# A change to a kernel

A Trainium2 kernel in raw Bass. Each change is traced through the code before it is run; then its result is given, and at the end why.

## The kernel

This version passes the check below. Parts that the changes do not touch are left out, as marked.

~~~python
from contextlib import ExitStack, contextmanager
import concourse.bass as bass
from concourse import mybir
ALU = mybir.AluOpType
ACT = mybir.ActivationFunctionType
F32 = mybir.dt.float32
BF16 = mybir.dt.bfloat16
I32 = mybir.dt.int32
U32 = mybir.dt.uint32
P = 128
EPS = 1e-5
NODES = 12500
C = 256
CG = C // P
NODE_TILES = -(-NODES // P)
NODES_PAD = NODE_TILES * P
EDGES = 200000
EDGE_TILES = -(-EDGES // P)
STEPS = EDGE_TILES + NODE_TILES - 1
STEP_CHUNKS = -(-STEPS // P)
EDGE_ROWS = STEP_CHUNKS * P
RING = 20
HALF = RING // 2
SUM_BANKS = 4
LEAD = 4
ROUNDS = STEPS // RING
assert ROUNDS * RING == STEPS and RING % SUM_BANKS == 0 and RING % LEAD == 0
# ... lines 28 to 33 stand in the diff
PAIRS = 2 * NODES_PAD
FFN_TILES = PAIRS // P + EXPERTS
FFN_UNROLL = 4
assert FFN_TILES % FFN_UNROLL == 0
FFN_LIST = FFN_TILES + 8
TABLE_TILES = EXPERTS * NODE_TILES + 16
TABLE_ROWS = TABLE_TILES * P
OUT_ROWS = NODES_PAD + P
def gate(eng, sem, value, passed):
    eng.wait_ge(sem, value)
    eng.sem_inc(passed, 1)
@contextmanager
def phase(nc, name):
    held = []
    def semaphore(n):
        held.append(nc.alloc_semaphore(name=f"{name}_{n}"))
        return held[-1]
    with ExitStack() as ctx:
        yield (lambda n, shape, dt: ctx.enter_context(nc.sbuf_tensor(f"{name}_{n}", shape, dt)),
               lambda n, shape, dt: ctx.enter_context(nc.psum_tensor(f"{name}_{n}", shape, dt)),
# ... lines 54 to 56 left out
def plan_steps(nc, d, t):
    with phase(nc, "pl") as (sb, ps, sem, ctx):
# ... lines 59 to 78 left out
        count = ps("count", [P, 512], F32)
        turned = ps("turned", [P, 4, 512], F32)
        s_in = sem("in")
        s_iota = sem("iota")
        s_chain = sem("chain")
# ... lines 84 to 91 left out
        s_turned = sem("turned")
        s_out = sem("out")
        s_ident = sem("ident")
# ... lines 95 to 99 left out
        block = ctx.enter_context(nc.Block())
        @block.sync
        def _(sp):
            with nc.allow_non_contiguous_dma(reason="one word of each row, 1664 in all"):
                sp.dma_start(last_dst[:], d["dst"].rearrange("(c p) e -> p c e", p=P)[:, :, P - 1]).then_inc(s_in, 16)
            with nc.allow_non_contiguous_dma(reason="256 words, one for each channel"):
                sp.dma_start(t["gamma"][:], d["gamma"].rearrange("(k p) -> p k", p=P)).then_inc(s_columns, 16)
                sp.dma_start(t["beta"][:], d["beta"].rearrange("(k p) -> p k", p=P)).then_inc(s_columns, 16)
            sp.wait_ge(s_node, 1)
            with nc.allow_non_contiguous_dma(reason="1664 words"):
                sp.dma_start(d["step_list"].rearrange("(c p) -> p c", p=P), step_node_i[:]).then_inc(s_list, 16)
            sp.wait_ge(s_list, 16)
            sp.dma_start(t["step_nodes"][0:1, :], d["step_list"].rearrange("(a n) -> a n", a=1)).then_inc(s_row, 16)
            sp.wait_ge(s_mask, 2)
            sp.dma_start(d["table"].rearrange("(p b) w -> p b w", p=P), t["pad_slots"][:]).then_inc(s_table, 16)
            sp.wait_ge(s_pad, 1)
            sp.dma_start(d["tokens"][NODES_PAD:OUT_ROWS, :], t["zeros"][:]).then_inc(s_table, 16)
            sp.dma_start(d["out"][NODES_PAD:OUT_ROWS, :], t["zeros"][:]).then_inc(s_table, 16)
            sp.wait_ge(s_row, 16)
            sp.wait_ge(s_table, 48)
            sp.wait_ge(s_columns, 32)
        @block.gpsimd
        def _(pool):
            pool.iota(tile_no_i[:], [[P, K]], base=1, channel_multiplier=1).then_inc(s_iota, 1)
            pool.iota(step_row_i[:], [[1, K * P]], base=0, channel_multiplier=0).then_inc(s_iota, 1)
            pool.memset(t["ident"][:], 0.0).then_inc(s_ident, 1)
# ... lines 126 to 145 left out
        def _(dve):
# ... lines 147 to 158 left out
            link(dve.tensor_tensor(entry[:], block_of_last[:], tile_no[:], ALU.add))
# ... lines 160 to 165 left out
            link(dve.tensor_scalar(step_no[:], tile_no[:], -1.0, None, ALU.add))
# ... lines 167 to 170 left out
            link(dve.tensor_tensor(step_node[:], step_no[:], step_tile[:], ALU.subtract))
            link(dve.tensor_scalar(step_node[:], step_node[:], float(P), None, ALU.mult))
# ... lines 173 to 176 left out
            for c in range(K):
                dve.tensor_scalar(f_dst[:, c, :], g_dst[:, c, :], step_node[:, c:c + 1], None,
                                  ALU.subtract).then_inc(s_float[1], 1)
            for g, (a, c0, c1) in enumerate(groups):
                dve.wait_ge(s_turned, g + 1)
                dest = (t["edge_src"], t["edge_dst"], t["edge_w"])[a]
                dve.tensor_copy(dest[:, c0 * P:c1 * P], turned[:, g % 4, 0:(c1 - c0) * P]).then_inc(s_out, 1)
        @block.tensor
        def _(pe):
            pe.wait_ge(s_entered, 1 + K)
            for c in range(K):
                for k in range(K):
                    last = pe.matmul(count[:, c:c + 1], entered[:, k, c * P:(c + 1) * P], ones_bf[:],
                                     start=(k == 0), stop=(k == K - 1))
            last.then_inc(s_count, 1)
            pe.wait_ge(s_ident, 2)
            for g, (a, c0, c1) in enumerate(groups):
                if g == 0:
                    pe.wait_ge(s_float[0], 1)
                if c0 == 0 and a == 1:
                    pe.wait_ge(s_float[1], K)
                if c0 == 0 and a == 2:
                    pe.wait_ge(s_rows[2], 16 * K)
                if g >= 4:
                    pe.wait_ge(s_out, g - 3)
                rows = (f_src, f_dst, g_ew)[a]
                for c in range(c0, c1):
                    last = pe.transpose(turned[:, g % 4, (c - c0) * P:(c - c0 + 1) * P], rows[:, c, :], t["ident"][:])
# ... lines 205 to 313 stand in the diff
        indices = sb("indices", [P, 2, HALF], I32)
        onehot = sb("onehot", [P, LEAD, P], F32)
        partial = ps("partial", [P, SUM_BANKS, 512], F32)
        s_message = [sem(f"s_message{k}") for k in range(RING)]
        s_index = sem("s_index")
        s_onehot = sem("s_onehot")
        s_multiplied = sem("s_multiplied")
        s_added = sem("s_added")
        s_zero = sem("s_zero")
        passed = sem("passed")
        sums = t["sums"]
        block = ctx.enter_context(nc.Block())
        @block.scalar
        def _(act):
            with act.Fori(0, ROUNDS) as i:
                for half in range(2):
                    first = i * RING + half * HALF
                    gate(act, s_multiplied, first + HALF, passed)
                    act.activation(indices[:, half, :], t["edge_src"][:, bass.ds(first, HALF)],
                                   ACT.Copy).then_inc(s_index, 1)
        @block.gpsimd
        def _(pool):
            with pool.Fori(0, ROUNDS) as i:
                for k in range(RING):
                    if k % HALF == 0:
                        gate(pool, s_index, i * 2 + k // HALF + 1, passed)
                    pool.indirect_dma_start(messages[:, k, :], None, source,
                                            bass.IndirectOffsetOnAxis(ap=indices[:, k // HALF, k % HALF:k % HALF + 1],
                                                                      axis=0)).then_inc(s_message[k], 16)
        @block.tensor
        def _(pe):
            pe.sem_inc(s_multiplied, RING)
            with pe.Fori(0, ROUNDS) as i:
                for k in range(RING):
                    n = i * RING + k
                    pe.wait_ge(s_onehot, n + 1)
                    pe.wait_ge(s_added, n + 1)
                    pe.wait_ge(s_message[k], i * 16 + 16)
                    for g in range(CG):
                        last = pe.matmul(partial[:, k % SUM_BANKS, g * P:(g + 1) * P],
                                         messages[:, k, g * P:(g + 1) * P], onehot[:, k % LEAD, :],
                                         start=True, stop=True)
                    last.then_inc(s_multiplied, 1)
        @block.vector
        def _(dve):
            def build(slot, step):
                return dve.tensor_scalar(onehot[:, slot, :], t["iota"][:], t["edge_dst"][:, bass.ds(step, 1)],
                                         t["edge_w"][:, bass.ds(step, 1)], ALU.is_equal, ALU.mult)
            dve.sem_inc(s_added, SUM_BANKS)
# ... lines 363 to 367 left out
            with dve.Fori(0, ROUNDS) as i:
                for k in range(RING):
# ... lines 370 to 376 left out
                    dve.tensor_tensor(where, where, partial[:, k % SUM_BANKS, 0:C].rearrange("p (g n) -> p g n", g=CG),
                                      ALU.add).then_inc(s_added, 1)
                    build(k % LEAD, n + LEAD).then_inc(s_onehot, 1)
def normalize_sums(nc, d, t, layer):
    with phase(nc, layer + "_ns") as (sb, ps, sem, ctx):
        U = 2
# ... lines 383 to 387 left out
        stats = sb("stats", [P, CG, CHUNKS + 1, 6], F32)
        moments = sb("moments", [P, CG, 2], F32)
        scale = sb("scale", [P, CG], F32)
        shift = sb("shift", [P, CG], F32)
        product = sb("product", [P, CG], F32)
        z = ps("z", [P, U * CG, 512], F32)
        s_w = sem("s_w")
        s_z = sem("s_z")
        s_biased = sem("s_biased")
        s_stats = sem("s_stats")
        s_var = sem("s_var")
        s_rstd = sem("s_rstd")
# ... lines 400 to 402 left out
        passed = sem("passed")
        block = ctx.enter_context(nc.Block())
# ... lines 405 to 410 left out
        def _(sp):
            sp.dma_start(w2[:], d[layer + "_w2"].rearrange("(k p) c -> p k c", p=P)).then_inc(s_w, 16)
            with nc.allow_non_contiguous_dma(reason="256 words, one for each channel"):
                sp.dma_start(b2[:], d[layer + "_b2"].rearrange("(k p) -> p k", p=P)).then_inc(s_w, 16)
                for n, bn in enumerate((layer, {"c1": "bn1", "c2": "bn2"}[layer])):
                    sp.dma_start(gains[:, n, :], d[bn + "_g"].rearrange("(k p) -> p k", p=P)).then_inc(s_w, 16)
                    sp.dma_start(shifts[:, n, :], d[bn + "_b"].rearrange("(k p) -> p k", p=P)).then_inc(s_w, 16)
            sp.wait_ge(s_w, 96)
        @block.tensor
        def _(pe):
            pe.wait_ge(s_w, 96)
            def product_of(chunk, u, col, cols):
                pe.wait_ge(s_biased, (chunk + 1) * CG)
                for co in range(CG):
                    for k in range(CG):
                        last = pe.matmul(z[:, u * CG + co, 0:cols], w2[:, k, co * P:(co + 1) * P],
                                         sums[:, k, bass.ds(col, cols)], start=(k == 0), stop=(k == CG - 1))
                last.then_inc(s_z, 1)
            over_chunks(pe, product_of)
        @block.scalar
        def _(act):
            act.preload_act_table(ACT.Relu)
            act.sem_inc(s_biased, U * CG)
            act.wait_ge(s_w, 96)
            def add_bias(chunk, u, col, cols):
                gate(act, s_z, chunk + 1, passed)
                for co in range(CG):
                    act.activation(sums[:, co, bass.ds(col, cols)], z[:, u * CG + co, 0:cols], ACT.Identity,
                                   bias=b2[:, co:co + 1]).then_inc(s_biased, 1)
            def first_norm(chunk, u, col, cols):
                for co in range(CG):
                    v = sums[:, co, bass.ds(col, cols)]
                    act.activation(v, v, ACT.Relu, bias=shift[:, co:co + 1],
                                   scale=scale[:, co:co + 1]).then_inc(s_relu, 1)
            over_chunks(act, add_bias)
            act.wait_ge(s_first, 1)
            over_chunks(act, first_norm)
        @block.gpsimd
        def _(pool):
            for n in range(2):
                pool.wait_ge(s_var, n + 1)
                for co in range(CG):
                    pool.tensor_tensor(moments[:, co, 1:2], moments[:, co, 1:2], t["minus_half"][:],
                                       ALU.pow).then_inc(s_rstd, 1)
        @block.vector
        def _(dve):
# ... lines 457 to 461 left out
            def statistics(ready, counted_from):
                def of_chunk(chunk, u, col, cols):
                    for co in range(CG):
                        gate(dve, ready, chunk * CG + (counted_from + co + 1), passed)
                        dve.bn_stats(stats[:, co, bass.ds(chunk, 1), :].rearrange("p a s -> p (a s)"),
                                     sums[:, co, bass.ds(col, cols)]).then_inc(s_stats, 1)
                return of_chunk
            def coefficients(which, to_scale, to_shift):
# ... lines 470 to 472 left out
                dve.tensor_scalar(moments[:, :, 1], moments[:, :, 1], EPS, None, ALU.add).then_inc(s_var, 1)
                dve.wait_ge(s_rstd, (which + 1) * CG)
# ... lines 475 to 478 left out
            dve.wait_ge(s_w, 96)
            coefficients(0, scale[:], shift[:]).then_inc(s_first, 1)
            over_chunks(dve, statistics(s_relu, 0))
            coefficients(1, t["bn_scale"][:], t["bn_shift"][:])
def project_hidden(nc, d, t):
    with phase(nc, "ph") as (sb, ps, sem, ctx):
        U = 2
        TILES = 4
        a = sb("a", [P, U, CG, COLS], F32)
        biased = sb("biased", [P, U, TILES, C], F32)
        h = sb("h", [P, U, TILES, C], F32)
        w1 = sb("w1", [P, CG, C], F32)
        b1 = sb("b1", [P, C], F32)
        product = ps("product", [P, TILES, 512], F32)
        s_w = sem("s_w")
        s_a = sem("s_a")
        s_product = sem("s_product")
        s_biased = sem("s_biased")
        s_h = sem("s_h")
        s_stored = [sem(f"s_stored{u}") for u in range(U)]
        passed = sem("passed")
        h_view = d["h2"].rearrange("(n p) c -> p n c", p=P)
        LAST = NODE_TILES - CHUNKS * TILES
        block = ctx.enter_context(nc.Block())
# ... lines 503 to 508 left out
        def _(sp):
            sp.dma_start(w1[:], d["c2_w1"].rearrange("(k p) c -> p k c", p=P)).then_inc(s_w, 16)
            sp.dma_start(b1[:], d["c2_b1"].partition_broadcast(P)).then_inc(s_w, 16)
            for u in range(U):
                sp.sem_inc(s_stored[u], 16)
            def store(i, chunk, u, tiles):
                sp.wait_ge(s_h, (chunk + 1) * TILES if tiles == TILES else CHUNKS * TILES + LAST)
                sp.dma_start(h_view[:, bass.ds(chunk * TILES, tiles), :], h[:, u, 0:tiles, :]
                             ).then_inc(s_stored[u], 16)
            over_chunks(sp, store)
            sp.wait_ge(s_stored[0], 16 * (CHUNKS // U + 2))
            sp.wait_ge(s_stored[1], 16 * (CHUNKS // U + 1))
            sp.wait_ge(s_w, 32)
        @block.scalar
        def _(act):
            act.preload_act_table(ACT.Relu)
            def norm(i, chunk, u, tiles):
                gate(act, s_product, (chunk + 1) * TILES, passed)
                for k in range(CG):
                    act.activation(a[:, u, k, 0:tiles * P], t["sums"][:, k, bass.ds(chunk * COLS, tiles * P)],
                                   ACT.Relu, bias=t["bn_shift"][:, k:k + 1],
                                   scale=t["bn_scale"][:, k:k + 1]).then_inc(s_a, 1)
            over_chunks(act, norm)
        @block.tensor
        def _(pe):
            pe.wait_ge(s_w, 32)
            pe.sem_inc(s_product, U * TILES)
            def multiply(i, chunk, u, tiles):
                for j in range(tiles):
                    n = chunk * TILES + j
                    if j == 0:
                        pe.wait_ge(s_a, (chunk + 1) * CG)
                    pe.wait_ge(s_biased, n + 1)
                    for k in range(CG):
                        last = pe.matmul(product[:, j, 0:C], a[:, u, k, j * P:(j + 1) * P], w1[:, k, :],
                                         start=(k == 0), stop=(k == CG - 1))
                    last.then_inc(s_product, 1)
            over_chunks(pe, multiply)
        @block.vector
        def _(dve):
            dve.wait_ge(s_w, 32)
            dve.sem_inc(s_biased, TILES)
            def bias(i, chunk, u, tiles):
                for j in range(tiles):
                    n = chunk * TILES + j
                    dve.wait_ge(s_product, U * TILES + n + 1)
                    if j == 0:
                        dve.wait_ge(s_stored[u], i * 16 + 16)
                    dve.tensor_tensor(biased[:, u, j, :], product[:, j, 0:C], b1[:], ALU.add).then_inc(s_biased, 1)
            over_chunks(dve, bias)
        @block.gpsimd
        def _(pool):
            def relu(i, chunk, u, tiles):
                for j in range(tiles):
                    gate(pool, s_biased, TILES + chunk * TILES + j + 1, passed)
                    if j == 0:
# ... lines 565 to 573 stand in the diff
        x = sb("x", [P, 2, G, C], F32)
        y = sb("y", [P, 2, CG, P], F32)
        residual = sb("residual", [P, G, C], F32)
        x1 = sb("x1", [P, G, C], F32)
        l1 = sb("l1", [P, G, C], F32)
        tokens = sb("tokens", [P, G, C], F32)
        affine = sb("affine", [P, 2, CG, P], F32)
        stats = sb("stats", [P, G, 6], F32)
        moments = sb("moments", [P, 2, G, 2], F32)
        down = sb("down", [P, 2, G], F32)
        wr = sb("wr", [P, CG, E], F32)
        br = sb("br", [P, G, E], F32)
        minus_half = sb("minus_half", [P, G], F32)
        logits = sb("logits", [P, G, E], F32)
        top = sb("top", [P, G, E], F32)
        which = sb("which", [P, G, E], U32)
        which_f = sb("which_f", [P, G, E], F32)
# ... lines 591 to 606 left out
        ps_y = ps("ps_y", [P, 2, 512], F32)
        ps_t = ps("ps_t", [P, 2, 512], F32)
        ps_l = ps("ps_l", [P, 512], F32)
        ps_c = ps("ps_c", [P, 512], F32)
        s_w = sem("s_w")
        s_const = sem("s_const")
        s_const2 = sem("s_const2")
        s_x = [sem("s_x_in0"), sem("s_x_in1")]
        s_y = sem("s_y")
        s_turned = sem("s_turned")
# ... lines 617 to 619 left out
        s_x1 = sem("s_x1")
        s_x1_stored = sem("s_x1_stored")
        s_stat = sem("s_stat")
        s_aggr = sem("s_aggr")
        s_var = sem("s_var")
        s_rstd = sem("s_rstd")
# ... lines 626 to 639 left out
        passed = sem("passed")
        x_view = d["x"].rearrange("(n p) c -> p n c", p=P)
        out_view = d["out"].rearrange("(n p) c -> p n c", p=P)
        token_view = d["tokens"].rearrange("(n p) c -> p n c", p=P)
        block = ctx.enter_context(nc.Block())
# ... lines 645 to 649 left out
        def _(sp):
            sp.dma_start(wr[:], d["wr"].rearrange("(k p) e -> p k e", p=P)).then_inc(s_w, 16)
            for g in range(G):
                sp.dma_start(br[:, g, :], d["br"].partition_broadcast(P)).then_inc(s_w, 16)
            sp.sem_inc(s_x1, 2 * G)
            sp.sem_inc(s_x1_stored, 16)
            sp.sem_inc(s_token_stored, 16)
            def move(g, u):
                sp.wait_ge(s_x1, (g + 1) * G)
                sp.dma_start(x[:, u, :, :], x_view[:, bass.ds(g * G, G), :]).then_inc(s_x[u], 16)
            def store(g):
                sp.wait_ge(s_x1, 2 * G + (g + 1) * G)
                sp.dma_start(out_view[:, bass.ds(g * G, G), :], x1[:]).then_inc(s_x1_stored, 16)
                sp.wait_ge(s_token, (g + 1) * G)
                sp.dma_start(token_view[:, bass.ds(g * G, G), :], tokens[:]).then_inc(s_token_stored, 16)
# ... lines 665 to 673 left out
            sp.wait_ge(s_x1_stored, 16 * (GROUPS + 1))
            sp.wait_ge(s_token_stored, 16 * (GROUPS + 1))
        @block.scalar
        def _(act):
            act.wait_ge(s_w, 16 * (G + 1))
            def body(i, g, u):
                for j in range(G):
# ... lines 681 to 683 left out
                    for k in range(CG):
                        act.activation(y[:, (u + j) % 2, k, :], t["sums"][:, k, bass.ds(n * P, P)], ACT.Identity,
                                       bias=t["bn_shift"][:, k:k + 1], scale=t["bn_scale"][:, k:k + 1]
                                       ).then_inc(s_y, 1)
                for j in range(G):
                    if j == 0:
                        act.wait_ge(s_down, g * 2 + 1)
                    act.activation(l1[:, j, :], x1[:, j, :], ACT.Identity, bias=down[:, 0, j:j + 1],
                                   scale=moments[:, 0, j, 1:2]).then_inc(s_l1, 1)
                for j in range(G):
# ... lines 694 to 696 left out
                    act.activation(tokens[:, j, :], l1[:, j, :], ACT.Identity, bias=down[:, 1, j:j + 1],
                                   scale=moments[:, 1, j, 1:2]).then_inc(s_token, 1)
# ... lines 699 to 703 left out
            def turn_affine(g, u, j):
                n = g * G + j
                act.wait_ge(s_back, 2 + n + 1)
                for k in range(CG):
                    act.activation(affine[:, (u + j) % 2, k, :], ps_t[:, (u + j) % 2, k * P:(k + 1) * P], ACT.Identity,
                                   bias=t["beta"][:, k:k + 1], scale=t["gamma"][:, k:k + 1]).then_inc(s_affine, 1)
# ... lines 710 to 712 left out
        def _(pe):
# ... lines 714 to 716 left out
            def logit(g, u, j):
                n = g * G + j
                pe.wait_ge(s_affine, (n + 1) * CG)
                for k in range(CG):
                    last = pe.matmul(ps_l[:, j * E:(j + 1) * E], affine[:, (u + j) % 2, k, :], wr[:, k, :],
                                     start=(k == 0), stop=(k == CG - 1))
                last.then_inc(s_logit, 1)
            def body(i, g, u):
                for j in range(G):
# ... lines 726 to 728 left out
                    for k in range(CG):
                        last = pe.transpose(ps_y[:, (u + j) % 2, k * P:(k + 1) * P], y[:, (u + j) % 2, k, :],
                                            t["ident"][:])
                    last.then_inc(s_turned, 1)
                for j in range(G):
# ... lines 734 to 739 left out
                    for k in range(CG):
                        last = pe.transpose(ps_t[:, (u + j) % 2, k * P:(k + 1) * P],
# ... lines 742 to 793 left out
                    dve.tensor_scalar(residual[:, j, :], x[:, u, j, :], t["node_stats"][:, bass.ds(node * 2, 1)],
                                      t["node_stats"][:, bass.ds(node * 2 + 1, 1)], ALU.subtract,
                                      ALU.mult).then_inc(s_res, 1)
# ... lines 797 to 867 left out
LINKS_ROUTE = 15 + 4 * GROUP
def list_tiles(nc, d, t):
    with phase(nc, "lt") as (sb, ps, sem, ctx):
        E, L = EXPERTS, FFN_LIST
# ... lines 872 to 885 left out
        block = ctx.enter_context(nc.Block())
        @block.tensor
        def _(pe):
            pe.matmul(counts_ps[:, 0:E], t["ones"][:], t["chosen_by"][:], start=True, stop=True).then_inc(s_counts, 1)
        @block.gpsimd
        def _(pool):
            pool.iota(tile_i[:], [[1, L]], base=0, channel_multiplier=0).then_inc(s_iota, 1)
# ... lines 893 to 919 left out
ROWS_HELD = 6
# ... lines 921 to 924 left out
def run_experts(nc, d, t):
    with phase(nc, "ffn") as (sb, ps, sem, ctx):
        E = EXPERTS
        w1 = sb("w1", [P, E * CG * HIDDEN], F32)
        w2 = sb("w2", [P, E * HG * C], F32)
        b1 = sb("b1", [P, E * HIDDEN], F32)
# ... lines 931 to 934 left out
        pre = sb("pre", [P, 2, HIDDEN], F32)
        hidden = sb("hidden", [P, 2, HIDDEN], F32)
# ... lines 937 to 944 left out
        s_w = sem("s_w")
# ... lines 946 to 948 left out
        s_xT = sem("s_xT")
        s_one = sem("s_one")
        s_pre = sem("s_pre")
        s_hidden = sem("s_hidden")
# ... lines 953 to 959 left out
        passed = sem("passed")
        block = ctx.enter_context(nc.Block())
# ... lines 962 to 964 left out
        def _(sp):
            sp.dma_start(w1[:].rearrange("p (e k h) -> p e k h", e=E, k=CG),
                         d["w1"].rearrange("e (k p) h -> p e k h", p=P)).then_inc(s_w, 16)
            sp.dma_start(b1[:], d["b1"].rearrange("e h -> (e h)").partition_broadcast(P)).then_inc(s_w, 16)
            sp.dma_start(w2[:].rearrange("p (e k c) -> p e k c", e=E, k=HG),
                         d["w2"].rearrange("e (k p) c -> p e k c", p=P)).then_inc(s_w, 16)
            sp.dma_start(b2[:], d["b2"].rearrange("e c -> (e c)").partition_broadcast(P)).then_inc(s_w, 16)
            def load(tile, k):
                first = sp.value_load(t["tile_slot"][0:1, bass.ds(tile, 1)], min_val=0, max_val=TABLE_ROWS - P)
                sp.dma_start(table[:, k, :], d["table"][bass.ds(first, P), :]).then_inc(s_table[k], 16)
            for k in range(TABLE_AHEAD):
                load(k, k)
            with sp.Fori(0, FFN_ROUNDS) as i:
                for k in range(F):
                    s = i * F + k
                    gate(sp, s_free, s + TABLE_AHEAD + 2, passed)
                    load(s + TABLE_AHEAD, (k + TABLE_AHEAD) % F)
            for k in range(F):
                sp.wait_ge(s_table[k], 16 * (FFN_ROUNDS + (1 if k < TABLE_AHEAD else 0)))
        @block.gpsimd
        def _(pool):
# ... lines 986 to 991 left out
            pool.sem_inc(s_free, TABLES)
            for k in range(GATHER_AHEAD):
                gather(k, 0, k)
            with pool.Fori(0, FFN_ROUNDS) as i:
                for k in range(F):
# ... lines 997 to 1002 left out
                    pool.indirect_dma_start(d["out"], bass.IndirectOffsetOnAxis(ap=table[:, k, 0:1], axis=0),
                                            result[:, k % 2, :], None, compute_op=ALU.add).then_inc(s_scatter, 16)
# ... lines 1005 to 1008 left out
        def _(pe):
            def turn_rows(s, k, round_):
                pe.wait_ge(s_rows[k % ROWS_HELD], round_ * 16 + 16)
                if not isinstance(s, int) or s > 0:
                    pe.wait_ge(s_xT, s * CG)
                for g in range(CG):
                    last = pe.transpose(ps_x[:, g * P:(g + 1) * P], rows[:, k % ROWS_HELD, g * P:(g + 1) * P],
                                        t["ident"][:])
                last.then_inc(s_xturn, 1)
            def first_product(s, q):
                e = pe.value_load(t["tile_expert"][0:1, bass.ds(s, 1)], min_val=0, max_val=E - 1)
                pe.wait_ge(s_xT, (s + 1) * CG)
                pe.wait_ge(s_pre, s + 1)
                for g in range(CG):
                    last = pe.matmul(ps_1[:, q, :], xT[:, q, g, :],
                                     w1[:, bass.ds(e * (CG * HIDDEN) + g * HIDDEN, HIDDEN)],
                                     start=(g == 0), stop=(g == CG - 1))
                last.then_inc(s_one, 1)
            def turn_hidden(s, q):
                pe.wait_ge(s_hidden, 2 + s + 1)
                for g in range(HG):
                    last = pe.transpose(ps_h[:, q, g * P:(g + 1) * P], hidden[:, q, g * P:(g + 1) * P], t["ident"][:])
                last.then_inc(s_hturn, 1)
            def second_product(s, q):
                e = pe.value_load(t["tile_expert"][0:1, bass.ds(s, 1)], min_val=0, max_val=E - 1)
                pe.wait_ge(s_hT, s + 1)
                pe.wait_ge(s_yb, s + 1)
                for g in range(HG):
                    last = pe.matmul(ps_2[:, q, 0:C], hT[:, q, g * P:(g + 1) * P],
                                     w2[:, bass.ds(e * (HG * C) + g * C, C)], start=(g == 0), stop=(g == HG - 1))
                last.then_inc(s_two, 1)
            pe.wait_ge(s_w, W)
            pe.sem_inc(s_xturn, ROWS_HELD)
            pe.sem_inc(s_one, 2)
            pe.sem_inc(s_two, 2)
            turn_rows(0, 0, 0)
            turn_rows(1, 1, 0)
            first_product(0, 0)
            with pe.Fori(0, FFN_ROUNDS) as i:
                for k in range(F):
                    s = i * F + k
                    turn_hidden(s, k % 2)
                    first_product(s + 1, (k + 1) % 2)
                    turn_rows(s + 2, k + 2, i * 2 + (k + 2) // ROWS_HELD)
                    second_product(s, k % 2)
        @block.scalar
        def _(act):
            act.wait_ge(s_w, W)
            act.sem_inc(s_hidden, 2)
            act.sem_inc(s_result, 2)
            act.preload_act_table(ACT.Gelu)
            def scale_rows(s, q):
                gate(act, s_xturn, ROWS_HELD + s + 1, passed)
                gate(act, s_one, s + 1, passed)
# ... lines 1063 to 1080 stand in the diff
                                   scale=table[:, k, 1:2].bitcast(F32)).then_inc(s_result, 1)
        @block.vector
        def _(dve):
            dve.wait_ge(s_w, W)
            dve.sem_inc(s_pre, 2)
            dve.sem_inc(s_yb, 2)
            def bias_one(s, q):
                e = dve.value_load(t["tile_expert"][0:1, bass.ds(s, 1)], min_val=0, max_val=E - 1)
                gate(dve, s_one, 2 + s + 1, passed)
                gate(dve, s_hidden, s + 1, passed)
                dve.tensor_tensor(pre[:, q, :], ps_1[:, q, :], b1[:, bass.ds(e * HIDDEN, HIDDEN)],
                                  ALU.add).then_inc(s_pre, 1)
            bias_one(0, 0)
            with dve.Fori(0, FFN_ROUNDS) as i:
                for k in range(F):
                    s = i * F + k
                    q = k % 2
                    bias_one(s + 1, (k + 1) % 2)
                    e = dve.value_load(t["tile_expert"][0:1, bass.ds(s, 1)], min_val=0, max_val=E - 1)
                    gate(dve, s_two, 2 + s + 1, passed)
                    gate(dve, s_result, s + 1, passed)
                    dve.tensor_tensor(yb[:, q, :], ps_2[:, q, 0:C], b2[:, bass.ds(e * C, C)],
                                      ALU.add).then_inc(s_yb, 1)
def kernel_program(nc, d):
    with ExitStack() as ctx:
        sb = lambda n, s, dt: ctx.enter_context(nc.sbuf_tensor(n, s, dt))
        t = {
            "ident": sb("ident", [P, P], F32),
            "ones": sb("ones", [P, P], F32),
            "before": sb("before", [P, P], F32),
            "minus_half": sb("minus_half", [P, 1], F32),
            "zeros": sb("zeros", [P, C], F32),
# ... lines 1113 to 1121 left out
            "node_mean": sb("node_mean", [P, 2, 2], F32),
            "node_stats": sb("node_stats", [P, NODE_TILES * 2], F32),
# ... lines 1124 to 1178 left out
~~~

## The check

Each version is built for the chip and then run in the instruction-level simulator with its race detector on. The run must end, and the outputs must be finite and agree with the reference within bounds. A version can fail by a data race, a semaphore race, a deadlock, NaN or inf, wrong values, a read of memory that it has not written, or a refusal by the build. The simulator fills memory that was never written with NaN and refuses most reads of bytes that still belong to an earlier tile.

## Change 1, to the kernel above

~~~diff
--- before.py
+++ after.py
@@ -28,6 +28,9 @@
 COLS = 512
 CHUNKS = NODES // COLS
 REST = NODES - CHUNKS * COLS
+GROUP = 7
+GROUPS = NODE_TILES // GROUP
+assert GROUPS * GROUP == NODE_TILES and GROUPS % 2 == 0
 EXPERTS = 8
 HIDDEN = 512
 HG = HIDDEN // P
@@ -205,109 +208,162 @@
                 last.then_inc(s_turned, 1)
 def project_input(nc, d, t):
     with phase(nc, "pi") as (sb, ps, sem, ctx):
-        U = 2
-        x = sb("x", [P, U, C], F32)
-        stats = sb("stats", [P, U, 6], F32)
-        xn = sb("xn", [P, U, C], F32)
-        xnT = sb("xnT", [P, U, C], F32)
-        hb = sb("hb", [P, U, C], F32)
+        G = GROUP
+        x = sb("x", [P, 2, G, C], F32)
+        stats = sb("stats", [P, G, 6], F32)
+        moments = sb("moments", [P, G, 2], F32)
+        xn = sb("xn", [P, 2, G, C], F32)
+        xnT = sb("xnT", [P, G, C], F32)
+        biased = sb("biased", [P, 2, G, C], F32)
+        h = sb("h", [P, 2, G, C], F32)
         w1 = sb("w1", [P, CG, C], F32)
         b1 = sb("b1", [P, C], F32)
-        psT = ps("psT", [P, U, 512], F32)
-        psH = ps("psH", [P, U, 512], F32)
-        s_w = sem("w")
-        s_x = [sem(f"x{u}") for u in range(U)]
-        s_xn = sem("s_xn")
-        s_T = sem("s_T")
-        s_xT = sem("s_xT")
-        s_H = sem("s_H")
-        s_hb = sem("s_hb")
-        s_h = sem("s_h")
-        s_st = [sem(f"st{u}") for u in range(U)]
+        minus_half = sb("minus_half", [P, G], F32)
+        turned = ps("turned", [P, 3, 512], F32)
+        product = ps("product", [P, 4, 512], F32)
+        s_w = sem("s_w")
+        s_x = [sem("s_x0"), sem("s_x1")]
+        s_stat = sem("s_stat")
+        s_aggr = sem("s_aggr")
         s_var = sem("s_var")
         s_rstd = sem("s_rstd")
-        chain = sem("chain")
+        s_kept = sem("s_kept")
+        s_xn = sem("s_xn")
+        s_turned = sem("s_turned")
+        s_xnT = sem("s_xnT")
+        s_product = sem("s_product")
+        s_biased = sem("s_biased")
+        s_h = sem("s_h")
+        s_stored = [sem("s_stored0"), sem("s_stored1")]
+        s_half = sem("s_half")
         passed = sem("passed")
         x_view = d["x"].rearrange("(n p) c -> p n c", p=P)
         h_view = d["h"].rearrange("(n p) c -> p n c", p=P)
         block = ctx.enter_context(nc.Block())
-        R = NODE_TILES // U
-        LINKS = 2
         @block.sync
         def _(sp):
             sp.dma_start(w1[:], d["c1_w1"].rearrange("(k p) c -> p k c", p=P)).then_inc(s_w, 16)
             sp.dma_start(b1[:], d["c1_b1"].partition_broadcast(P)).then_inc(s_w, 16)
-            sp.sem_inc(s_xn, U)
-            with sp.Fori(0, R) as i:
-                for u in range(U):
-                    sp.wait_ge(s_xn, i * U + u + 1)
-                    sp.dma_start(x[:, u, :], x_view[:, bass.ds(i * U + u, 1), :].rearrange("p a c -> p (a c)")
-                                 ).then_inc(s_x[u], 16)
+            sp.sem_inc(s_xn, 2 * G)
+            with sp.Fori(0, GROUPS // 2) as i:
+                for u in range(2):
+                    sp.wait_ge(s_xn, (i * 2 + u + 1) * G)
+                    sp.dma_start(x[:, u, :, :], x_view[:, bass.ds((i * 2 + u) * G, G), :]).then_inc(s_x[u], 16)
+            sp.wait_ge(s_w, 32)
         @block.vector
         def _(dve):
             dve.wait_ge(s_w, 32)
-            with dve.Fori(0, R) as i:
-                for u in range(U):
-                    n = i * U + u
-                    links = n * LINKS
-                    dve.wait_ge(s_x[u], i * 16 + 16)
-                    dve.bn_stats(stats[:, u, :], x[:, u, :]).then_inc(chain, 1)
-                    gate(dve, chain, links + 1, passed)
-                    mv = t["node_mean"][:, u, :]
-                    dve.bn_aggr(mv, stats[:, u, :]).then_inc(chain, 1)
-                    dve.wait_ge(chain, links + 2)
-                    rstd = t["node_mean"][:, u, 1:2]
-                    dve.tensor_scalar(rstd, rstd, EPS, None, ALU.add).then_inc(s_var, 1)
-                    dve.wait_ge(s_T, n + 1)
-                    dve.wait_ge(s_rstd, n + 1)
-                    dve.tensor_scalar(xn[:, u, :], x[:, u, :], mv[:, 0:1], rstd, ALU.subtract,
-                                      ALU.mult).then_inc(s_xn, 1)
-                    dve.tensor_copy(t["node_stats"][:, bass.ds(n * 2, 2)], mv)
-                    dve.wait_ge(s_H, n + 1)
-                    gate(dve, s_st[u], i * 16 + 16, passed)
-                    dve.tensor_tensor(hb[:, u, :], psH[:, u, 0:C], b1[:], ALU.add).then_inc(s_hb, 1)
+            dve.sem_inc(s_biased, 4)
+            def normalize(i, g, u):
+                gate(dve, s_x[u], i * 16 + 16, passed)
+                for j in range(G):
+                    dve.bn_stats(stats[:, j, :], x[:, u, j, :]).then_inc(s_stat, 1)
+                for j in range(G):
+                    gate(dve, s_stat, g * G + j + 1, passed)
+                    dve.bn_aggr(moments[:, j, :], stats[:, j, :]).then_inc(s_aggr, 1)
+                gate(dve, s_aggr, (g + 1) * G, passed)
+                dve.tensor_scalar(moments[:, :, 1], moments[:, :, 1], EPS, None, ALU.add).then_inc(s_var, 1)
+            def scale(i, g, u):
+                gate(dve, s_rstd, g + 1, passed)
+                dve.tensor_copy(t["node_stats"][:, bass.ds(g * (2 * G), 2 * G)],
+                                moments[:].rearrange("p g s -> p (g s)")).then_inc(s_kept, 1)
+                for j in range(G):
+                    dve.tensor_scalar(xn[:, u, j, :], x[:, u, j, :], moments[:, j, 0:1], moments[:, j, 1:2],
+                                      ALU.subtract, ALU.mult).then_inc(s_xn, 1)
+                gate(dve, s_kept, g + 1, passed)
+                gate(dve, s_xn, (g + 3) * G, passed)
+            def bias(g, u):
+                for j in range(G):
+                    n = g * G + j
+                    dve.wait_ge(s_product, G + n + 1)
+                    dve.wait_ge(s_h, n + 1)
+                    dve.tensor_tensor(biased[:, u, j, :], product[:, j % 4, 0:C], b1[:], ALU.add).then_inc(s_biased, 1)
+            normalize(0, 0, 0)
+            scale(0, 0, 0)
+            with dve.Fori(0, GROUPS // 2 - 1) as i:
+                normalize(i, i * 2 + 1, 1)
+                bias(i * 2, 0)
+                scale(i, i * 2 + 1, 1)
+                normalize(i + 1, i * 2 + 2, 0)
+                bias(i * 2 + 1, 1)
+                scale(i + 1, i * 2 + 2, 0)
+            normalize(GROUPS // 2 - 1, GROUPS - 1, 1)
+            bias(GROUPS - 2, 0)
+            scale(GROUPS // 2 - 1, GROUPS - 1, 1)
+            bias(GROUPS - 1, 1)
+        @block.gpsimd
+        def _(pool):
+            pool.memset(minus_half[:], -0.5).then_inc(s_half, 1)
+            pool.wait_ge(s_half, 1)
+            with pool.Fori(0, GROUPS) as g:
+                gate(pool, s_var, g + 1, passed)
+                pool.tensor_tensor(moments[:, :, 1], moments[:, :, 1], minus_half[:], ALU.pow).then_inc(s_rstd, 1)
         @block.tensor
         def _(pe):
             pe.wait_ge(s_w, 32)
-            pe.sem_inc(s_T, U)
-            pe.sem_inc(s_hb, U)
-            with pe.Fori(0, R) as i:
-                for u in range(U):
-                    n = i * U + u
-                    pe.wait_ge(s_xn, U + n + 1)
-                    for k in range(CG):
-                        last = pe.transpose(psT[:, u, k * P:(k + 1) * P], xn[:, u, k * P:(k + 1) * P], t["ident"][:])
-                    last.then_inc(s_T, 1)
-                    pe.wait_ge(s_xT, n + 1)
-                    pe.wait_ge(s_hb, n + 1)
-                    for k in range(CG):
-                        last = pe.matmul(psH[:, u, 0:C], xnT[:, u, k * P:(k + 1) * P], w1[:, k, :],
-                                         start=(k == 0), stop=(k == CG - 1))
-                    last.then_inc(s_H, 1)
+            pe.sem_inc(s_product, G)
+            def multiply(g, u, j):
+                n = g * G + j
+                pe.wait_ge(s_xnT, 3 + n + 1)
+                pe.wait_ge(s_biased, bank_free(g, j))
+                for k in range(CG):
+                    last = pe.matmul(product[:, j % 4, 0:C], xnT[:, j, k * P:(k + 1) * P], w1[:, k, :],
+                                     start=(k == 0), stop=(k == CG - 1))
+                last.then_inc(s_product, 1)
+            def bank_free(g, j):
+                return 4 + g * G + (j - 3 if j > 3 else 0)
+            with pe.Fori(0, GROUPS // 2) as i:
+                for u in range(2):
+                    g = i * 2 + u
+                    for j in range(G):
+                        n = g * G + j
+                        pe.wait_ge(s_xn, 2 * G + n + 1)
+                        pe.wait_ge(s_xnT, 3 + g * G + (j - 2 if j > 2 else 0))
+                        for k in range(CG):
+                            last = pe.transpose(turned[:, j % 3, k * P:(k + 1) * P], xn[:, u, j, k * P:(k + 1) * P],
+                                                t["ident"][:])
+                        last.then_inc(s_turned, 1)
+                        if j > 0:
+                            multiply(g, u, j - 1)
+                    multiply(g, u, G - 1)
         @block.scalar
         def _(act):
-            for u in range(U):
-                act.sem_inc(s_st[u], 16)
             act.preload_act_table(ACT.Relu)
-            with act.Fori(0, R) as i:
-                for u in range(U):
-                    n = i * U + u
-                    act.wait_ge(s_T, U + n + 1)
-                    act.activation(xnT[:, u, :], psT[:, u, 0:C], ACT.Copy).then_inc(s_xT, 1)
-                    act.wait_ge(s_hb, U + n + 1)
-                    act.activation(hb[:, u, :], hb[:, u, :], ACT.Relu).then_inc(s_h, 1)
-                    act.wait_ge(s_h, n + 1)
-                    act.dma_start(h_view[:, bass.ds(n, 1), :].rearrange("p a c -> p (a c)"), hb[:, u, :]
-                                  ).then_inc(s_st[u], 16)
-            for u in range(U):
-                act.wait_ge(s_st[u], 16 * (R + 1))
-        @block.gpsimd
-        def _(pool):
-            with pool.Fori(0, R) as i:
-                for u in range(U):
-                    pool.wait_ge(s_var, i * U + u + 1)
-                    rstd = t["node_mean"][:, u, 1:2]
-                    pool.tensor_tensor(rstd, rstd, t["minus_half"][:], ALU.pow).then_inc(s_rstd, 1)
+            act.sem_inc(s_xnT, 3)
+            act.sem_inc(s_h, 2 * G)
+            for u in range(2):
+                act.sem_inc(s_stored[u], 16)
+            def relu(i, g, u, j):
+                n = g * G + j
+                act.wait_ge(s_biased, 4 + n + 1)
+                act.activation(h[:, u, j, :], biased[:, u, j, :], ACT.Relu).then_inc(s_h, 1)
+            def copy_out(g, j):
+                n = g * G + j
+                act.wait_ge(s_turned, n + 1)
+                act.wait_ge(s_product, n + 1)
+                act.activation(xnT[:, j, :], turned[:, j % 3, 0:C], ACT.Copy).then_inc(s_xnT, 1)
+            def store(g, u):
+                act.wait_ge(s_h, (g + 3) * G)
+                act.dma_start(h_view[:, bass.ds(g * G, G), :], h[:, u, :, :]).then_inc(s_stored[u], 16)
+            def group(i, g, u, former):
+                for j in range(G):
+                    copy_out(g, j)
+                if former is not None:
+                    gate(act, s_stored[1 - u], former * 16 + 16, passed)
+                    for j in range(G):
+                        relu(i, g - 1, 1 - u, j)
+                    store(g - 1, 1 - u)
+            group(0, 0, 0, None)
+            with act.Fori(0, GROUPS // 2 - 1) as i:
+                group(i, i * 2 + 1, 1, i)
+                group(i, i * 2 + 2, 0, i)
+            group(0, GROUPS - 1, 1, GROUPS // 2 - 1)
+            gate(act, s_stored[1], (GROUPS // 2 - 1) * 16 + 16, passed)
+            for j in range(G):
+                relu(0, GROUPS - 1, 1, j)
+            store(GROUPS - 1, 1)
+            for u in range(2):
+                act.wait_ge(s_stored[u], 16 * (GROUPS // 2 + 1))
 def sum_messages(nc, d, t, source, layer):
     with phase(nc, layer) as (sb, ps, sem, ctx):
         messages = sb("messages", [P, RING, C], F32)
@@ -565,9 +621,6 @@
                         gate(pool, s_stored[u], i * 16 + 16, passed)
                     pool.tensor_scalar(h[:, u, j, :], biased[:, u, j, :], 0.0, None, ALU.max).then_inc(s_h, 1)
             over_chunks(pool, relu)
-GROUP = 7
-GROUPS = NODE_TILES // GROUP
-assert GROUPS * GROUP == NODE_TILES
 def route_tokens(nc, d, t):
     with phase(nc, "rt") as (sb, ps, sem, ctx):
         G, E = GROUP, EXPERTS
@@ -1063,18 +1116,21 @@
                 for g in range(CG):
                     act.activation(xT[:, q, g, :], ps_x[:, g * P:(g + 1) * P], ACT.Identity,
                                    bias=t["beta"][:, g:g + 1], scale=t["gamma"][:, g:g + 1]).then_inc(s_xT, 1)
+            def activate(s, q):
+                gate(act, s_pre, 2 + s + 1, passed)
+                act.activation(hidden[:, q, :], pre[:, q, :], ACT.Gelu).then_inc(s_hidden, 1)
             scale_rows(0, 0)
             scale_rows(1, 1)
+            activate(0, 0)
             with act.Fori(0, FFN_ROUNDS) as i:
                 for k in range(F):
                     s = i * F + k
                     q = k % 2
-                    gate(act, s_pre, 2 + s + 1, passed)
-                    act.activation(hidden[:, q, :], pre[:, q, :], ACT.Gelu).then_inc(s_hidden, 1)
                     gate(act, s_hturn, s + 1, passed)
                     gate(act, s_two, s + 1, passed)
                     act.activation(hT[:, q, :], ps_h[:, q, :], ACT.Copy).then_inc(s_hT, 1)
                     scale_rows(s + 2, q)
+                    activate(s + 1, 1 - q)
                     gate(act, s_yb, 2 + s + 1, passed)
                     gate(act, s_free, s + TABLES, passed)
                     act.activation(result[:, q, :], yb[:, q, :], ACT.Copy,
~~~

### Trace

1. Hunks in order.
 - `GROUP = 7`, `GROUPS` move to the top, with a new evenness assert.
 - `project_input` is rewritten. Groups of seven tiles use `x`, `xn`, `biased`, `h` (two slots), `xnT`, `stats`, `moments` (one slot), PSUM `turned` (3 banks) and `product` (4 banks), with new semaphores. Stores stay on ACT.
 - The old `GROUP` definitions before `route_tokens` go.
 - In `run_experts`, Gelu becomes `activate`, called once before the loop and then as `activate(s + 1, 1 - q)` after `scale_rows`.

2. Constants. `NODE_TILES` = ceil(12500/128) = 98, so `GROUPS` = 14, which is even. PSUM: 3 + 4 = 7 banks of 8. Each transpose or matmul writes at most 256 fp32, inside one bank.

3. Space. The phase holds 4 × 14336 (`x`, `xn`, `biased`, `h`) + 7168 + 2048 + 1024 + 252 = 67836 bytes. `sums` is about 100352 if it is live here. The three edge arrays and `step_nodes` take about 26.6 KB, and `pad_slots` 6400. The remainder and the scopes stand in left-out lines, so no exact total can be formed; the visible parts fit in about 208 KiB.

4. Loads of `x`. SP adds 14 to `s_xn`. Group 0 waits 7, group 1 waits 14, group 2 waits 21, which needs the seven scales of group 0. Could the load overwrite a `bn_stats` source? Those finished before `gate(dve, s_stat, ...)`. `s_x[0]` waits are 16, 32, ... 112; group 2's load is issued only after DVE has passed the first one, so increments do not mix. The last, group 13, needs `s_xn` 98 = 14 + 12·7, reached by scale of group 11.

5. Statistics. `bn_aggr` j waits `g * G + j + 1`, which covers its own `bn_stats`. EPS waits for all seven aggregates. Pool waits `s_var` g+1, then raises to -0.5 in place; its `minus_half` is waited through `s_half`. DVE waits `s_rstd`. The Trainium skill's VectorE page warns that a pointer scalar written just before is read stale without a semaphore; here each such read sits behind `s_rstd`. The next group's `bn_aggr` overwrites `moments` only after `s_kept` g+1 and `s_xn` (g+3)·7, so the copy and scales have finished. `stats` is rewritten only after `s_aggr`. `node_stats` receives columns 14g to 14g+13, last 182 to 195 of 196, in mean/rstd pairs as `node * 2` and `node * 2 + 1` expect.

6. `xn` reuse. Can `scale` of group 2 overwrite slot 0 while PE still transposes group 0? `bias(1)` precedes it and waits `s_product` up to 7+14. Each product waited `s_xnT`, each of which waited `s_turned`, so all transposes of group 0 are complete.

7. `turned` banks. Order is 0,1,2,0,1,2,0. For j=0,1,2 the wait is `3 + g*G`: all former copies done. For j=3 it is one more (copy 0), for j=6 four more (copy 3, bank 0). Group 1's bank 0 follows j=6 of group 0 because `3 + 7` covers it. No shared bank access remains.

8. `product` banks. j=0..3 wait `4 + gG`, all former biases. j=4,5,6 add 1,2,3, the biases of j=0,1,2. Both uses of banks 0 to 2 are ordered. DVE reads after `G + n + 1`, its own product. `xnT[:, j]` is rewritten after `s_product` n+1, that is 7 + (n-7) + 1: the product of tile n-7 has read it.

9. `biased` and `h`. `bias` waits `s_h` n+1; with 14 credits, n=14 needs 15, the relu of tile 0. Relu waits `4 + n + 1`. `h` slot 0 for group 2 is written when i=1 with `s_stored[0]` at least 32, group 0's store. Tail: group 12 waits 112 = 16 + 6 stores; group 13 likewise on slot 1. The final wait 128 = 16 + 7 stores. A store waits `s_h` (g+3)·7 = 14 + 7(g+1), so all its rows are written.

10. Deadlock in this phase? DVE runs normalize 0, scale 0, normalize 1, bias 0, scale 1, normalize 2, bias 1, scale 2. PE group 0 stops at multiply 4 until bias of tile 0, which needs only normalize 1 and product 0. ACT copies group 0 meanwhile without any store. For group 1, multiply 4 needs bias of tile 7, with `s_h` 8 met by credits and `s_x[0]` 32 freed by scale 0. For group 2, multiply 4 needs bias 14, hence relu of tile 0; ACT issues that after copying group 1, before copying group 2. For group 3, bias 21 needs relu of tile 7, which follows the copies of group 2. The distance stays constant through group 13, whose relus come after its copies while bias 91 needs relu 77, group 11, done during group 12.

11. Semaphore credits. `s_xn` is incremented by SP and DVE. A wait of 14 + n + 1 can be met only with all of SP's 14 and n+1 ordered DVE increments; with fewer scales the total cannot reach it. The others (`s_product`, `s_biased`, `s_xnT`, `s_h`, `s_stored`) take their credits on their producing engine. `s_w` is waited at its full 32, by SP too.

12. Gelu move. Before the loop `activate(0,0)` waits `s_pre` 3, from `bias_one(0,0)`. At s, `activate(s+1)` waits s+4 = 2 credits plus biases 0..s+1. `bias_one(s+1)` needs `s_one` s+4, from `first_product(s+1)`, which follows `turn_hidden(s)` and needs `xT` s+1, scaled a trip earlier. It also needs `s_hidden` s+2, activations through s-1. DVE issues it before waiting for `s_two` of s, so no cycle forms. `scale_rows(s+2)` needs `turn_rows(s+2)`, which PE issues before `second_product(s)`.

13. Does the early Gelu overwrite `hidden` while it is transposed? Slot 1-q held tile s-1; ACT has passed `s_hturn` s+1, so that transpose is finished. `turn_hidden(s+1)` still waits 2+s+2, exactly that activation. `result` and `hT` keep their gates. At the last trip, s=203, `activate(204)` has a source, since DVE also runs `bias_one(204)`; nobody reads the extra output.

14. Module names: `GROUP` is defined before its users. `bank_free` is defined before `multiply` is called. DVE and ACT touch PSUM, Pool only SBUF.

15. Weighing: no fault was found. The riskiest new access is the rewrite of `xn` without a direct PE wait, closed by `dve.wait_ge(s_product, G + n + 1)` in the preceding `bias`. What stays open is the SBUF total, partly in left-out lines. The forecast is a pass.

Verdict before the run: it passes the check (chance of passing: 85 in 100).

### Result

The version passed the check.

## Why change 1 passed

A near version deadlocked:

~~~text
DeadlockException: Deadlock detected!
simulate(): machine quiescent with 14 timeline(s) still parked — deadlock:
  Core 0: DVE waits for ACT, ACT waits for PE, PE waits for DVE.
  The program has branches, so an instruction said to be still to come may never run.
  Core 0: DVE is stuck at I-822 (TensorTensor, kernel.py:282): pi_s_h (Sem113) is 7 and must be >= 8. ACT I-1260 (Activation, kernel.py:341) would add 1, but comes 5 instructions after I-1247, where ACT is stuck; 27 more instructions would add to it.
[cut]
~~~

From that version to this one (the hunks that bear on the fault; one other is left out):

~~~diff
--- before.py
+++ after.py
@@ -215,5 +215,5 @@
         xn = sb("xn", [P, 2, G, C], F32)
         xnT = sb("xnT", [P, G, C], F32)
-        biased = sb("biased", [P, G, C], F32)
+        biased = sb("biased", [P, 2, G, C], F32)
         h = sb("h", [P, 2, G, C], F32)
         w1 = sb("w1", [P, CG, C], F32)
@@ -275,23 +273,23 @@
                 gate(dve, s_kept, g + 1, passed)
                 gate(dve, s_xn, (g + 3) * G, passed)
-            def bias(g):
+            def bias(g, u):
                 for j in range(G):
                     n = g * G + j
                     dve.wait_ge(s_product, G + n + 1)
                     dve.wait_ge(s_h, n + 1)
-                    dve.tensor_tensor(biased[:, j, :], product[:, j % 4, 0:C], b1[:], ALU.add).then_inc(s_biased, 1)
+                    dve.tensor_tensor(biased[:, u, j, :], product[:, j % 4, 0:C], b1[:], ALU.add).then_inc(s_biased, 1)
             normalize(0, 0, 0)
             scale(0, 0, 0)
             with dve.Fori(0, GROUPS // 2 - 1) as i:
                 normalize(i, i * 2 + 1, 1)
-                bias(i * 2)
+                bias(i * 2, 0)
                 scale(i, i * 2 + 1, 1)
                 normalize(i + 1, i * 2 + 2, 0)
-                bias(i * 2 + 1)
+                bias(i * 2 + 1, 1)
                 scale(i + 1, i * 2 + 2, 0)
             normalize(GROUPS // 2 - 1, GROUPS - 1, 1)
-            bias(GROUPS - 2)
+            bias(GROUPS - 2, 0)
             scale(GROUPS // 2 - 1, GROUPS - 1, 1)
-            bias(GROUPS - 1)
+            bias(GROUPS - 1, 1)
         @block.gpsimd
         def _(pool):
@@ -333,5 +331,5 @@
             act.preload_act_table(ACT.Relu)
             act.sem_inc(s_xnT, 3)
-            act.sem_inc(s_h, G)
+            act.sem_inc(s_h, 2 * G)
             for u in range(2):
                 act.sem_inc(s_stored[u], 16)
@@ -339,5 +337,5 @@
                 n = g * G + j
                 act.wait_ge(s_biased, 4 + n + 1)
-                act.activation(h[:, u, j, :], biased[:, j, :], ACT.Relu).then_inc(s_h, 1)
+                act.activation(h[:, u, j, :], biased[:, u, j, :], ACT.Relu).then_inc(s_h, 1)
             def copy_out(g, j):
                 n = g * G + j
@@ -346,5 +344,5 @@
                 act.activation(xnT[:, j, :], turned[:, j % 3, 0:C], ACT.Copy).then_inc(s_xnT, 1)
             def store(g, u):
-                act.wait_ge(s_h, (g + 2) * G)
+                act.wait_ge(s_h, (g + 3) * G)
                 act.dma_start(h_view[:, bass.ds(g * G, G), :], h[:, u, :, :]).then_inc(s_stored[u], 16)
             def group(i, g, u, former):
~~~

The tightest place is the loop through `bias`, `multiply` and `group`. ACT issues all seven `copy_out` calls of group 1 before the first `relu` of group 0. PE issues the transpose of j = 6 only after `multiply(1, 4)`, which waits `s_biased` 4 + 7 + 1 = 12, the bias of tile 7. That bias waits `s_h` 8.

Here `act.sem_inc(s_h, 2 * G)` gives 14 credits, so 8 is met before any relu. The first wait that needs a relu is tile 14's, 15 = 14 + 1, and ACT issues relu 0 before copying group 2. The credits match the storage: `biased` has two slots, so tile n + 14 overwrites tile n only after relu n.

The near version had `act.sem_inc(s_h, G)` and one slot of `biased`. Its message says `pi_s_h` "is 7 and must be >= 8": tile 7's bias in DVE waits for relu 0. ACT is parked five instructions before the `Activation` that would add 1, likely at the copy of tile 13, which needs PE, which needs DVE. The 1 + 27 increments named are the 28 relus in the code text.

The deciding rule comes from the code: the credit must cover every tile whose bias has to finish before the first relu is issued. The message confirms it.

The trace in hindsight. The forecast was right. Step 10 decided it, with step 9's count of 14 credits: group 1's `multiply` 4 needs "`s_h` 8 met by credits", and relu 0 precedes the copies of group 2. Step 15 names the `xn` rewrite as riskiest; the near run broke at the `s_h` credit, which steps 9 and 10 had closed. Step 3 rests partly on left-out lines: the shapes of `sums`, the edge arrays, `step_nodes` and `pad_slots` are not printed. The pass settles that space doubt for the build. Step 13's claim that nobody reads the extra `hidden` output agrees with the printed PE loop, whose last `turn_hidden` is for s = 203. Chip behaviour: not run.

To carry over. When a software pipeline delays a consumer by a whole group, find the first producer wait that needs that consumer, and check that the initial credits and the buffer slots both cover every item the producer must finish before the consumer is issued.
